# A change to a kernel

A Trainium2 kernel in raw Bass. Each change is traced through the code before it is run; then its result is given, and at the end why.

## The inputs

The reference program's inputs, by name, type and shape:

~~~text
L0_attn_hidden_states: float32 [16, 512, 256]
L0_attn_mu0: float32 [256]
L0_attn_W_x0: float32 [160, 256]
L0_attn_W_x2: float32 [256, 160]
L0_attn_x_bias: float32 [5, 256]
L0_attn_W_r: float32 [128, 256]
L0_attn_W_w1: float32 [64, 256]
L0_attn_W_w2: float32 [128, 64]
L0_attn_b_w2: float32 [128]
L0_attn_W_k: float32 [128, 256]
L0_attn_W_v: float32 [256, 256]
L0_attn_W_g: float32 [256, 256]
L0_attn_bonus: float32 [4, 32]
L0_attn_gn_weight: float32 [256]
L0_attn_gn_bias: float32 [256]
L0_attn_W_o: float32 [256, 256]
L0_ffn_w1: float32 [1024, 256]
L0_ffn_b1: float32 [1024]
L0_ffn_w2: float32 [256, 1024]
L0_ffn_b2: float32 [256]
~~~

## The kernel

This version passes the check below. Parts that the changes do not touch are left out, as marked.

~~~python
from contextlib import ExitStack
import concourse.bass as bass
from concourse import mybir
ALU = mybir.AluOpType
ACT = mybir.ActivationFunctionType
AX_X = mybir.AxisListType.X
F32 = mybir.dt.float32
F16 = mybir.dt.float16
U8 = mybir.dt.uint8
P = 128
LN_EPS = 1e-5
GN_EPS = 1e-5
def rwkv6_gated_ffn(nc, x, mu0, wx0, wx2, x_bias, wr, ww1, ww2, b_w2, wk, wv, wg, bonus,
                    gn_w, gn_b, wo, w1_rows, w1_cols, b1, w2_rows, w2_cols, b2,
                    ident, level_masks, head_ones, out):
    B, T, HID = x.shape
    HB = HID // P
    C = T // P
    NH = head_ones.shape[1]
    DK = P // NH
    DV = wv.shape[2] // NH
    VD = NH * DV
    NMU = x_bias.shape[2]
    R = wx0.shape[2] // 8
    GLR = ww2.shape[0] // 2
    MT = w1_rows.shape[1]
    Q = P // 2
    L = Q.bit_length() - 1
    HALF = Q // 2
    NQ = T // Q
    CH = C * NH
    HC = C // 2
    HT = HC * P
    HG = HC * NH
    HP = NH // 2
    BANK = 512
    MW, MR, MK, MV, MG = 1, 0, 2, 3, 4
    ORDER = (MW, MR, MK, MV, MG)
    with ExitStack() as ctx:
        def sb(name, shape, dt):
            return ctx.enter_context(nc.sbuf_tensor(name, shape, dt))
        def sem(name):
            return ctx.enter_context(nc.semaphore(name))
        front_ps = ctx.enter_context(nc.psum_tensor("front_ps", [P, 2 * 512], F32))
        back_ps = ctx.enter_context(nc.psum_tensor("back_ps", [P, 2 * 512], F32))
        hid_ps = ctx.enter_context(nc.psum_tensor("hid_ps", [P, 2, T], F32))
        ffn_ps = ctx.enter_context(nc.psum_tensor("ffn_ps", [P, HB, T], F32))
        mu0_s = sb("mu0_s", [P, HB], F32)
# ... lines 49 to 69 left out
        b2_s = sb("b2_s", [P, HB], F32)
        alpha1 = sb("alpha1", [P, MT], F32)
        alpha2 = sb("alpha2", [P, HB], F32)
        sign1 = sb("sign1", [P, HB, MT * P], F16)
        sign2 = sb("sign2", [P, MT, HID], F16)
        ident_s = sb("ident_s", [P, P], F32)
        ident_q = sb("ident_q", [P, Q], F32)
        masks_s = sb("masks_s", [P, L, HALF], U8)
        ones_s = sb("ones_s", [P, NH], F32)
        xt = sb("xt", [P, C, HID], F32)
        stats = sb("stats", [P, C, 6], F32)
        meanvar = sb("meanvar", [P, C, 2], F32)
        var_eps = sb("var_eps", [P, C], F32)
        rstd = sb("rstd", [P, C], F32)
        minus_half = sb("minus_half", [P, CH], F32)
        xnT = sb("xnT", [P, HB, T + 1], F32)
        xh = sb("xh", [P, HB, T], F16)
        xl = sb("xl", [P, HB, T], F16)
        delta = sb("delta", [P, HB, T], F32)
        y0 = sb("y0", [P, HB, T], F32)
# ... lines 90 to 107 left out
        zh = sb("zh", [P, HB, T], F32)
        gate = sb("gate", [P, HB, T], F32)
        xres = sb("xres", [P, C, HID], F32)
        RK = sb("RK", [P, 2, T], F32)
        Dw = [dF] + [sb(f"D{l}", [P, T >> l], F32) for l in range(1, L + 1)]
        zd = sb("zd", [P, T], F32)
        p0 = sb("p0", [P, CH], F32)
        Rx = sb("Rx", [P, 2, NQ * NH * HALF], F32)
        PT = sb("PT", [P, CH, Q], F32)
        Kt = sb("Kt", [P, C, P], F32)
        vf = sb("vf", [P, C, VD], F32)
        St = sb("St", [P, NQ - 1, DV], F32)
        Sx = sb("Sx", [P, NQ - 1, HP, DV], F32)
# ... lines 121 to 138 left out
        zeros_ready = sem("zeros_ready")
# ... lines 140 to 143 left out
        setup_dve = sem("setup_dve")
# ... lines 145 to 152 left out
        xnT_psum = sem("xnT_psum")
        xnT_ready = sem("xnT_ready")
        xh_ready = sem("xh_ready")
        xl_ready = sem("xl_ready")
        delta_ready = sem("delta_ready")
        y0_ready = sem("y0_ready")
# ... lines 159 to 169 left out
        mus_psum = sem("mus_psum")
        yt_ready = sem("yt_ready")
# ... lines 172 to 194 left out
        gate_ready = sem("gate_ready")
        xres_loaded = sem("xres_loaded")
        rk_taken = sem("rk_taken")
        zd_ready = sem("zd_ready")
        D_ready = sem("D_ready")
        diag_psum = sem("diag_psum")
        p0_ready = sem("p0_ready")
        diag_done = sem("diag_done")
        rx_ready = sem("rx_ready")
        lev_psum = sem("lev_psum")
        sel_done = sem("sel_done")
        r_upd = sem("r_upd")
        k_upd = sem("k_upd")
# ... lines 208 to 214 left out
        o_psum = [sem(f"o_psum{b}") for b in range(2)]
# ... lines 216 to 230 left out
        def wait(eng, s, value):
            if not (isinstance(value, int) and value <= 0):
                eng.wait_ge(s, value)
        def blocks(ap, half, m):
            return ap.rearrange("p (b two m) -> p b two m", two=2, m=m)[:, :, half, :]
        def decay_of(l, half):
            m = 1 << l
            return Dw[l][:, :].rearrange("p (b two) -> p b two", two=2)[:, :, half:half + 1]\
                .to_broadcast([P, T // (2 * m), m])
        def rows(eng, body):
            body((1, 0, 0), None, None)
            body((2, 1, 1), (1, 0, 0), None)
            body((3, 2, 2), (2, 1, 1), (1, 0, 0))
            with eng.Fori(2, B - 1) as i:
                before = eng.snap(i - 1)
                here = eng.snap(i + 0)
                after = eng.snap(i + 1)
                last = eng.snap(i + 2)
                body((last, after, after), (after, here, here), (here, before, before))
            body(None, (B, B - 1, B - 1), (B - 1, B - 2, B - 2))
            body(None, None, (B, B - 1, B - 1))
        def held(eng, value):
            if not isinstance(value, int):
                eng.lower_val(value)
            return value
        def later(row):
            return None if row and isinstance(row[2], int) and row[2] == 0 else row
        def do(step, row, *args):
            if row:
                step(*row, *args)
        block = ctx.enter_context(nc.Block())
        @block.sync
        def _(sp):
            def load_x(n, p, i):
                wait(sp, xnT_psum, p)
                sp.dma_start(xt[:, :, :], x_tok[i]).then_inc(x_loaded, 16)
            def load_residual(n, p, j):
                wait(sp, stored, 16 * p)
                sp.dma_start(xres[:, :, :], x_tok[j]).then_inc(xres_loaded, 16)
            def stack(n, p, _):
                sp.wait_ge(xph_ready, n)
                wait(sp, mus_psum, NMU * p)
                for row, k in enumerate((MR, MK, MV, MG)):
                    for q in range(4):
                        if row == 0 and q == 2:
                            sp.wait_ge(xpl_ready, n)
                        part = (xph, xph, xpl, xpl)[q]
                        sp.dma_start(xps[R * q:R * q + R, k, :], part[R * row:R * row + R, :])\
                            .then_inc(xps_loaded[k], 16)
            def store(n, p, j):
                for b in range(2):
                    sp.wait_ge(out_ready[b], n)
                sp.dma_start(out_tok[j], xres[:, :, :]).then_inc(stored, 16)
            load_x(1, 0, 0)
            for dst, src in first_loads:
                sp.dma_start(dst[:], src).then_inc(first_loaded, 16)
            for dst, src in loads:
                sp.dma_start(dst if dst is masks_f else dst[:], src).then_inc(const_loaded, 16)
            def body(A, F, K):
                do(stack, F)
                do(load_x, later(A))
                do(load_residual, K)
                do(store, K)
            rows(sp, body)
            sp.wait_ge(stored, 16 * B)
        @block.scalar
        def _(act):
            act.dma_start(w1_rows_s, w1_rows).then_inc(ffn_w_loaded, 16)
            act.dma_start(w2_rows_s, w2_rows).then_inc(ffn_w_loaded, 16)
            act.dma_start(w1_cols_s, w1_cols).then_inc(ffn_w_loaded, 16)
            act.dma_start(w2_cols_s, w2_cols).then_inc(ffn_w_loaded, 16)
            front_halves = front_ps[:, :].rearrange("p (a t) -> p a t", a=HB)
            hid_halves = hid_ps[:, :, :]
            def x_out(n, p, _):
                act.wait_ge(xnT_psum, n)
                wait(act, y_ready, NMU * p)
                act.activation(xnT[:, :, 1:T + 1], hid_halves, ACT.Copy).then_inc(xnT_ready, 1)
            def x_high(n, p, _):
                act.wait_ge(xnT_psum, n)
                wait(act, hid_psum, MT * p)
                act.activation(xh[:, :, :], hid_halves, ACT.Copy).then_inc(xh_ready, 1)
            def gelu(n, p, _, m):
                if m == 0 and isinstance(p, int) and p == 0:
                    act.wait_ge(alphas_ready, 1)
                act.wait_ge(hid_psum, MT * p + m + 1)
                wait(act, ffn2_done, MT * p + max(m - 1, 0))
                wait(act, hl_ready, MT * p + max(m - 1, 0))
                for dst, done in ((hh, hh_ready), (hf, gelu_done)):
                    act.activation(dst[:, m % 2, :], hid_ps[:, m % 2, :], ACT.Gelu,
                                   bias=b1_s[:, m:m + 1], scale=alpha1[:, m:m + 1]).then_inc(done, 1)
# ... lines 321 to 333 left out
            def xpw_tanhs(n, p, _):
                act.wait_ge(xpw_psum, n)
                wait(act, mus_psum, NMU * (p - 1) + 1)
                act.activation(xps[:, MW, :], front_ps[:, 0:T], ACT.Tanh).then_inc(xpw_high, 1)
                wait(act, xpw_ready, p)
                act.activation(xpt[:, 0, :], front_ps[:, 0:T], ACT.Tanh).then_inc(xpw_tanh, 1)
            def xp_tanhs(n, p, _):
                act.wait_ge(xp_psum, n)
                for k in (MR, MK, MV, MG):
                    wait(act, xps_loaded[k], 64 * p)
                act.activation(xph[:, :], front_ps[:, T:2 * T], ACT.Tanh).then_inc(xph_ready, 1)
                wait(act, xpl_ready, p)
                act.activation(xpt[:, 1, :], front_ps[:, T:2 * T], ACT.Tanh).then_inc(xp_tanh, 1)
            def y0_high(n, p, _):
                act.wait_ge(y0_ready, n)
                wait(act, xp_psum, p)
                act.activation(y0h[:, :, :], y0[:, :, :], ACT.Copy).then_inc(y0h_ready, 1)
            def w_tanh(n, p, _):
                act.wait_ge(w1_psum, n)
                wait(act, w2_psum, p)
                act.activation(wst[:, :], front_ps[:, 0:T], ACT.Tanh).then_inc(wsth_ready, 1)
                wait(act, wst_ready, p)
                act.activation(wt[:, :], front_ps[:, 0:T], ACT.Tanh).then_inc(wt_ready, 1)
            def decay(n, p, _):
                act.wait_ge(w2_psum, n)
                act.activation(ew[:, :], front_ps[:, 0:T], ACT.Exp, bias=bw2_s[:, 0:1])\
                    .then_inc(ew_ready, 1)
                act.wait_ge(ew_ready, n)
                wait(act, r_upd, L * (p - 1) + 1)
                wait(act, k_upd, L * (p - 1) + 1)
                wait(act, D_ready, L * (p - 1) + 1)
                act.activation(dF[:, :], ew[:, :], ACT.Exp, scale=-1.0).then_inc(d_ready, 1)
            def r_out(n, p, _):
                act.wait_ge(r_psum, n)
                wait(act, zd_ready, p)
                act.activation(rkF[:, 0, :], front_ps[:, T:2 * T], ACT.Copy).then_inc(r_ready, 1)
            def k_out(n, p, _):
                act.wait_ge(k_psum, n)
                act.activation(rkF[:, 1, :], front_ps[:, 0:T], ACT.Copy).then_inc(k_ready, 1)
            def v_out(n, p, _):
                act.wait_ge(v_psum, n)
                wait(act, o_psum[1], p)
                act.activation(vf[:, :, :].rearrange("p a b -> p (a b)"), front_ps[:, :], ACT.Copy)\
                    .then_inc(v_ready, 1)
            def g_tanh(n, p, _):
                act.wait_ge(g_psum, n)
                wait(act, sg_ready, p)
                act.activation(tg[:, :, :], front_halves, ACT.Tanh, scale=0.5).then_inc(tg_ready, 1)
            def kt_out(n, p, _):
                act.wait_ge(kt_psum, n)
                wait(act, u_psum, p)
                act.activation(Kt[:, :, :].rearrange("p c k -> p (c k)"), back_ps[:, 0:C * P], ACT.Copy)\
                    .then_inc(kt_ready, 1)
            def o_square(n, p, _, b):
                act.wait_ge(o_psum[b], n)
                wait(act, oT_psum[b], p)
                act.activation(on[:, b * HG:(b + 1) * HG, :].rearrange("p a b -> p (a b)"),
                               back_ps[:, b * BANK:(b + 1) * BANK], ACT.Square).then_inc(osq_ready[b], 1)
            def o_affine(n, p, _, a):
                act.wait_ge(oT_psum[a], n)
                for m in range(HB):
                    wait(act, s_psum[m], p)
                act.activation(og[:, a, :], back_ps[:, a * BANK:(a + 1) * BANK], ACT.Identity,
                               bias=gnb_s[:, a:a + 1], scale=gnw_s[:, a:a + 1]).then_inc(oT_ready[a], 1)
            def z_out(n, p, _):
                act.wait_ge(ffn2_done, MT * n)
                wait(act, gate_ready, p)
                for a in range(HB):
                    last = act.activation(zh[:, a, :], ffn_ps[:, a, :], ACT.Identity,
                                          bias=b2_s[:, a:a + 1], scale=alpha2[:, a:a + 1])
                last.then_inc(zh_ready, 1)
            def z_tanh(n, p, _):
                act.wait_ge(zh_ready, n)
                for b in range(2):
                    wait(act, sgt_ready[b], p)
                act.activation(gate[:, :, :], zh[:, :, :], ACT.Tanh).then_inc(tz_ready, 1)
            x_out(1, 0, 0)
            x_high(1, 0, 0)
            y0_high(1, 0, 0)
            act.wait_ge(ffn_w_loaded, 64)
            act.activation(w1_rows_s, w1_rows_s, ACT.Abs).then_inc(abs_done, 1)
            act.activation(w2_rows_s, w2_rows_s, ACT.Abs).then_inc(abs_done, 1)
            act.activation(sign1[:, :, :].rearrange("p a b -> p (a b)"), w1_cols_s, ACT.Sign)
            act.activation(sign2[:, :, :].rearrange("p a b -> p (a b)"), w2_cols_s, ACT.Sign)\
                .then_inc(sign_done, 1)
            act.wait_ge(setup_dve, 1)
            act.wait_ge(setup_pool, 1)
            def body(A, F, K):
                do(expand, K, 5)
                do(gelu, F, 5)
                do(k_out, F)
                do(kt_out, K)
                do(gelu, F, 6)
                do(gelu, F, 7)
                do(o_square, K, 0)
                do(o_square, K, 1)
                do(v_out, F)
                do(x_out, later(A))
                do(x_high, later(A))
                do(expand, F, 0)
                do(o_affine, K, 1)
                do(o_affine, K, 0)
                do(g_tanh, F)
                do(y0_high, later(A))
                do(gelu, A, 0)
                do(gelu, A, 1)
                do(z_out, F)
                do(z_tanh, F)
                do(xp_tanhs, A)
                do(xpw_tanhs, A)
                do(gelu, A, 2)
                do(expand, F, 1)
                do(gelu, A, 3)
                do(expand, F, 2)
                do(expand, F, 3)
                do(w_tanh, A)
                do(gelu, A, 4)
                do(expand, F, 4)
                do(decay, A)
                do(r_out, A)
            rows(act, body)
        @block.gpsimd
        def _(pool):
            pool.memset(Sx[:, :, :, :], 0.0)
            pool.memset(xnT[:, :, 0:1], 0.0)
            pool.memset(minus_half[:, :], -0.5).then_inc(zeros_ready, 1)
            def k_step(n, p, _, l):
                m = 1 << l
                pool.wait_ge(lev_psum, L * p + l + 1)
                if l:
                    pool.wait_ge(k_upd, L * p + l)
                    pool.wait_ge(D_ready, L * p + l)
                else:
                    pool.wait_ge(rk_taken, n)
                    pool.wait_ge(d_ready, n)
                early = blocks(RK[:, 1, :], 0, m)
                pool.tensor_tensor(early, early, decay_of(l, 1), ALU.mult).then_inc(k_upd, 1)
            def h_low(n, p, _, m):
                pool.wait_ge(gelu_done, MT * p + m + 1)
                wait(pool, ffn2_done, MT * p + max(m - 1, 0))
                pool.tensor_tensor(hl[:, m % 2, :], hf[:, m % 2, :], hh[:, m % 2, :], ALU.subtract)\
                    .then_inc(hl_ready, 1)
            def mix_sum(n, p, _, o):
                pool.wait_ge(yt_ready, NMU * p + o + 1)
                used = (w1_psum, r_psum, k_psum, v_psum, g_psum)
                wait(pool, used[o - 2], n) if o >= 2 else wait(pool, used[4 - o], p)
                pool.tensor_tensor(yy[:, o % 2, :].rearrange("p (a t) -> p a t", a=HB),
                                   yt[:, o % 2, :].rearrange("p (a t) -> p a t", a=HB),
                                   xnT[:, :, 1:T + 1], ALU.add).then_inc(y_ready, 1)
            def ln_power(n, p, _):
                pool.wait_ge(ln_var, n)
                wait(pool, xn_ready, p)
                pool.tensor_tensor(rstd[:, :], var_eps[:, :], minus_half[:, 0:C], ALU.pow)\
                    .then_inc(ln_rstd, 1)
            def diagonal_in(n, p, _):
                pool.wait_ge(p0_ready, n)
                wait(pool, o_psum[1], p)
                pool.tensor_tensor(PT[:, :, :], ident_q[:, :].unsqueeze(1).to_broadcast([P, CH, Q]),
                                   p0[:, :].unsqueeze(2).to_broadcast([P, CH, Q]), ALU.mult)\
                    .then_inc(diag_done, 1)
            def x_low(n, p, _):
                pool.wait_ge(xnT_ready, n)
                pool.wait_ge(xh_ready, n)
                pool.tensor_tensor(xl[:, :, :], xnT[:, :, 1:T + 1], xh[:, :, :], ALU.subtract)\
                    .then_inc(xl_ready, 1)
            def o_power(n, p, _, b):
                half = slice(b * HG, (b + 1) * HG)
                pool.wait_ge(ss_eps_ready[b], n)
                wait(pool, on_ready[b], p)
                pool.tensor_tensor(rs[:, half], ss[:, half], minus_half[:, half], ALU.pow)\
                    .then_inc(rs_ready[b], 1)
            pool.wait_ge(zeros_ready, 1)
            ln_power(1, 0, 0)
            x_low(1, 0, 0)
            pool.wait_ge(sign_done, 1)
            pool.memset(Rx[:, :, :], 0.0).then_inc(setup_pool, 1)
            pool.wait_ge(setup_dve, 1)
            pool.wait_ge(alphas_ready, 1)
            def body(A, F, K):
                do(diagonal_in, K)
                do(k_step, K, 0)
                do(h_low, F, 2)
                do(k_step, K, 1)
                do(mix_sum, F, 0)
                do(mix_sum, F, 1)
                do(k_step, K, 2)
                do(h_low, F, 3)
                do(k_step, K, 3)
                do(h_low, F, 4)
                do(mix_sum, F, 2)
                do(ln_power, later(A))
                do(k_step, K, 4)
                do(k_step, K, 5)
                do(h_low, F, 5)
                do(mix_sum, F, 3)
                do(h_low, F, 6)
                do(mix_sum, F, 4)
                do(h_low, F, 7)
                do(o_power, K, 0)
                do(o_power, K, 1)
                do(x_low, later(A))
                do(h_low, A, 0)
                do(h_low, A, 1)
            rows(pool, body)
        @block.vector
        def _(dve):
            step = [0]
            def then(ins):
                step[0] += 1
                ins.then_inc(su, 1)
                dve.wait_ge(su, step[0])
            def ln_stats_step(n, p, _):
                dve.wait_ge(x_loaded, 16 * n)
                for c in range(C):
                    last = dve.bn_stats(stats[:, c, :], xt[:, c, :])
                last.then_inc(ln_stats, 1)
                dve.wait_ge(zeros_ready, 1)
                dve.wait_ge(ln_stats, n)
                for c in range(C):
                    last = dve.bn_aggr(meanvar[:, c, :], stats[:, c, :])
                last.then_inc(ln_aggr, 1)
                dve.wait_ge(ln_aggr, n)
                wait(dve, ln_rstd, p)
                dve.tensor_scalar(var_eps[:, :], meanvar[:, :, 1], LN_EPS, None, ALU.add)\
                    .then_inc(ln_var, 1)
            def ln_apply(n, p, _):
                dve.wait_ge(ln_rstd, n)
                for c in range(C):
                    last = dve.tensor_scalar(xt[:, c, :], xt[:, c, :], meanvar[:, c, 0:1],
                                             rstd[:, c:c + 1], ALU.subtract, ALU.mult)
                last.then_inc(xn_ready, 1)
            def shift(n, p, _):
                dve.wait_ge(xnT_ready, n)
                dve.tensor_tensor(delta[:, :, :], xnT[:, :, 0:T], xnT[:, :, 1:T + 1], ALU.subtract)\
                    .then_inc(delta_ready, 1)
            def first_mix(n, p, _):
                dve.wait_ge(delta_ready, n)
                for a in range(HB):
                    last = dve.scalar_tensor_tensor(y0[:, a, :], delta[:, a, :], mu0_s[:, a:a + 1],
                                                    xnT[:, a, 1:T + 1], ALU.mult, ALU.add)
                last.then_inc(y0_ready, 1)
            def y0_low(n, p, _):
                dve.wait_ge(y0h_ready, n)
                dve.wait_ge(y0_ready, n)
                wait(dve, xp_psum, p)
                dve.tensor_tensor(y0l[:, :, :], y0[:, :, :], y0h[:, :, :], ALU.subtract)\
                    .then_inc(y0l_ready, 1)
            def split_xpw(n, p, _):
                dve.wait_ge(xpw_tanh, n)
                dve.wait_ge(xpw_high, n)
                low = slice(2 * R, 4 * R)
                dve.tensor_tensor(xps[low, MW, :], xpt[low, 0, :], xps[low, MW, :], ALU.subtract)\
                    .then_inc(xpw_ready, 1)
            def split_xp(n, p, _):
                dve.wait_ge(xp_tanh, n)
                for k in (MR, MK, MV, MG):
                    wait(dve, xps_loaded[k], 64 * p)
                dve.wait_ge(xph_ready, n)
                dve.tensor_tensor(xpl[:, :], xpt[:, 1, :], xph[:, :], ALU.subtract)\
                    .then_inc(xpl_ready, 1)
            def mix(n, p, _, o):
                k = ORDER[o]
                dve.wait_ge(mus_psum, NMU * p + o + 1)
                wait(dve, y_ready, NMU * p + max(o - 1, 0))
                for a in range(HB):
                    last = dve.scalar_tensor_tensor(yt[:, o % 2, a * T:(a + 1) * T],
                                                    front_ps[:, a * T:(a + 1) * T], xb_s[:, a, k:k + 1],
                                                    delta[:, a, :], ALU.add, ALU.mult)
                last.then_inc(yt_ready, 1)
            def split_w(n, p, _):
                dve.wait_ge(wt_ready, n)
                dve.wait_ge(wsth_ready, n)
                dve.tensor_tensor(wst[GLR:P, :], wt[GLR:P, :], wst[GLR:P, :], ALU.subtract)\
                    .then_inc(wst_ready, 1)
            def g_silu(n, p, _):
                dve.wait_ge(tg_ready, n)
                for b in range(2):
                    wait(dve, og_ready[b], p)
                dve.scalar_tensor_tensor(sg[:, :, :], tg[:, :, :], 1.0,
                                         front_ps[:, :].rearrange("p (a t) -> p a t", a=HB),
                                         ALU.add, ALU.mult).then_inc(sg_ready, 1)
            def z_silu(n, p, _):
                dve.wait_ge(tz_ready, n)
                dve.scalar_tensor_tensor(gate[:, :, :], gate[:, :, :], 1.0, zh[:, :, :],
                                         ALU.add, ALU.mult).then_inc(gate_ready, 1)
            def take(n, p, _):
                dve.wait_ge(r_ready, n)
                dve.wait_ge(k_ready, n)
                wait(dve, o_psum[1], p)
                dve.tensor_copy(RK[:, :, :], rkF[:, :, :]).then_inc(rk_taken, 1)
            def bonus_in(n, p, _):
                dve.wait_ge(r_ready, n)
                dve.wait_ge(k_ready, n)
                wait(dve, diag_psum, p)
                dve.scalar_tensor_tensor(zd[:, :], rkF[:, 0, :], u_s[:, 0:1], rkF[:, 1, :],
                                         ALU.mult, ALU.mult).then_inc(zd_ready, 1)
            def decays(n, p, _, levels):
                for l in levels:
                    pair = Dw[l - 1][:, :].rearrange("p (b two) -> p b two", two=2)
                    if l > 1:
                        dve.wait_ge(D_ready, L * p + l - 1)
                    else:
                        dve.wait_ge(d_ready, n)
                        wait(dve, k_upd, L * p)
                    dve.tensor_tensor(Dw[l][:, :], pair[:, :, 0], pair[:, :, 1], ALU.mult)\
                        .then_inc(D_ready, 1)
            def diagonal_out(n, p, _):
                dve.wait_ge(diag_psum, n)
                wait(dve, diag_done, p)
                dve.tensor_copy(p0[:, :].rearrange("p (b g) -> p b g", b=2),
                                back_ps[:, :].rearrange("p (b x) -> p b x", b=2)[:, :, 0:CH // 2]).then_inc(p0_ready, 1)
            def select(n, p, _, l):
                m = 1 << l
                before = held(dve, L * p + l) if l else n
                made = held(dve, L * p + l + 1)
                dve.wait_ge(setup_dve, 1)
                dve.wait_ge(sel_done if l else diag_done, before)
                dve.wait_ge(lev_psum, made)
                dst = PT[:, :, :].rearrange("p g (b two m) -> p g b two m", two=2, m=m)[:, :, :, 1, :]
                src = back_ps[:, :].rearrange("p (g x) -> p g x", x=Q)[:, :, 0:HALF].rearrange("p g (b m) -> p g b m", m=m)
                msk = masks_s[:, l, :].rearrange("p (b m) -> p b m", m=m).unsqueeze(1)\
                    .to_broadcast([P, CH, HALF // m, m])
                dve.copy_predicated(dst, msk, src).then_inc(sel_done, 1)
            def r_step(n, p, _, l):
                m = 1 << l
                dve.wait_ge(rx_ready, L * p + l + 1)
                if l:
                    dve.wait_ge(D_ready, L * p + l)
                    dve.wait_ge(r_upd, L * p + l)
                else:
                    dve.wait_ge(rk_taken, n)
                    dve.wait_ge(d_ready, n)
                late = blocks(RK[:, 0, :], 1, m)
                dve.tensor_tensor(late, late, decay_of(l, 0), ALU.mult).then_inc(r_upd, 1)
# ... lines 668 to 679 left out
            def spread(n, p, _):
                dve.wait_ge(st_ready, (NQ - 1) * n)
                wait(dve, o_psum[1], p)
                for h in range(NH):
                    q = slice(DK * h, DK * h + DK)
                    last = dve.tensor_copy(Sx[q, :, h % HP, :], St[q, :, :])
                last.then_inc(sx_ready, 1)
            def o_variance(n, p, _, b):
                half = slice(b * HG, (b + 1) * HG)
                dve.wait_ge(osq_ready[b], n)
                dve.tensor_reduce(ss[:, half], on[:, half, :], AX_X, ALU.add).then_inc(ss_ready[b], 1)
                dve.wait_ge(ss_ready[b], n)
                dve.tensor_scalar(ss[:, half], ss[:, half], DV * GN_EPS, None, ALU.add)\
                    .then_inc(ss_eps_ready[b], 1)
            def o_normalise(n, p, _, b):
                half = slice(b * HG, (b + 1) * HG)
                dve.wait_ge(rs_ready[b], n)
                dve.tensor_tensor(on[:, half, :],
                                  back_ps[:, b * BANK:(b + 1) * BANK].rearrange("p (g v) -> p g v", v=DV),
                                  rs[:, half].unsqueeze(2).to_broadcast([P, HG, DV]), ALU.mult)\
                    .then_inc(on_ready[b], 1)
            def o_gate(n, p, _, a):
                dve.wait_ge(oT_ready[a], n)
                dve.wait_ge(sg_ready, n)
                dve.tensor_tensor(og[:, a, :], og[:, a, :], sg[:, a, :], ALU.mult).then_inc(og_ready[a], 1)
            def s_gate(n, p, _, m):
                dve.wait_ge(s_psum[m], n)
                dve.wait_ge(gate_ready, n)
                wait(dve, outT_psum[m], p)
                dve.tensor_tensor(sgt[:, m, :], back_ps[:, m * BANK:(m + 1) * BANK], gate[:, m, :], ALU.mult)\
                    .then_inc(sgt_ready[m], 1)
            def residual(n, p, _, m):
                chan = slice(m * P, (m + 1) * P)
                dve.wait_ge(outT_psum[m], n)
                dve.wait_ge(xres_loaded, 16 * n)
                dve.tensor_tensor(xres[:, :, chan],
                                  back_ps[:, m * BANK:(m + 1) * BANK].rearrange("p (c h) -> p c h", c=C),
                                  xres[:, :, chan], ALU.add).then_inc(out_ready[m], 1)
            ln_stats_step(1, 0, 0)
            ln_apply(1, 0, 0)
            dve.wait_ge(first_loaded, 16 * len(first_loads))
            shift(1, 0, 0)
            first_mix(1, 0, 0)
            dve.wait_ge(const_loaded, 16 * len(loads))
            full_masks = masks_f.rearrange("p (l k) -> p l k", k=P // 2)
            for j in range(2):
                half = slice(j * Q, (j + 1) * Q)
                dve.tensor_copy(masks_s[half, :, :], full_masks[half, 0:L, j * HALF:(j + 1) * HALF])
                dve.tensor_copy(ident_q[half, :], ident_s[half, half])
            then(dve.tensor_copy(wx0_h[:, :, :], wx0_f[:, :, :]))
# ... lines 730 to 754 left out
            def body(A, F, K):
                do(mix, F, 0)
                do(r_step, K, 1)
                do(select, K, 0)
                do(mix, F, 1)
                do(r_step, K, 2)
                do(select, K, 1)
                do(r_step, K, 3)
                do(decays, K, range(4, 7))
                do(split_w, F)
                do(mix, F, 2)
                do(select, K, 2)
                do(r_step, K, 4)
                do(ln_stats_step, later(A))
                do(select, K, 3)
                do(mix, F, 3)
                do(r_step, K, 5)
                do(select, K, 4)
                do(select, K, 5)
                do(z_silu, K)
                do(mix, F, 4)
                do(states, K)
                do(spread, K)
                do(ln_apply, later(A))
                do(decays, F, range(1, 4))
                do(o_variance, K, 0)
                do(o_variance, K, 1)
                do(take, F)
                do(bonus_in, F)
                do(o_normalise, K, 1)
                do(o_normalise, K, 0)
                do(shift, later(A))
                do(first_mix, later(A))
                do(o_gate, K, 1)
                do(o_gate, K, 0)
                do(g_silu, F)
                do(y0_low, later(A))
                do(r_step, F, 0)
                do(s_gate, K, 1)
                do(s_gate, K, 0)
                do(residual, K, 1)
                do(residual, K, 0)
                do(split_xpw, A)
                do(split_xp, A)
                do(diagonal_out, F)
            rows(dve, body)
        @block.tensor
        def _(pe):
            def mm(dst, pairs, start=True, stop=True):
                for k, (a, b) in enumerate(pairs):
                    last = pe.matmul(dst, a, b, start=start and k == 0, stop=stop and k == len(pairs) - 1,
                                     skip_group_check=True)
                return last
            def x_transpose(n, p, _):
                pe.wait_ge(xn_ready, n)
                wait(pe, gelu_done, MT * p)
                for c in range(C):
                    for a in range(HB):
                        last = pe.transpose(hid_ps[:, a, c * P:(c + 1) * P],
                                            xt[:, c, a * P:(a + 1) * P], ident_s[:, :])
                last.then_inc(xnT_psum, 1)
            def mix_rank(n, p, _):
                pe.wait_ge(y0l_ready, n)
                wait(pe, sg_ready, p)
                for k, done in ((0, xpw_psum), (1, xp_psum)):
                    cols = slice(k * P, (k + 1) * P)
                    mm(front_ps[:, k * T:(k + 1) * T],
                       [(w[:, a, cols], y[:, a, :]) for a in range(HB)
                        for w, y in ((wx0_h, y0h), (wx0_l, y0h), (wx0_h, y0l))]).then_inc(done, 1)
            def ffn1(n, p, _, m):
                if m == 0:
                    pe.wait_ge(xh_ready, n)
                    pe.wait_ge(xl_ready, n)
                wait(pe, gelu_done, MT * p + max(m - 1, 0))
                mm(hid_ps[:, m % 2, :], [(sign1[:, a, m * P:(m + 1) * P], part[:, a, :])
                                         for a in range(HB) for part in (xh, xl)]).then_inc(hid_psum, 1)
            def ffn2(n, p, _, m):
                if m == 0:
                    wait(pe, zh_ready, p)
                pe.wait_ge(hl_ready, MT * p + m + 1)
                for a in range(HB):
                    last = mm(ffn_ps[:, a, :], [(sign2[:, m, a * P:(a + 1) * P], part[:, m % 2, :])
                                                for part in (hh, hl)], start=m == 0, stop=m == MT - 1)
                last.then_inc(ffn2_done, 1)
            def mus(n, p, _, o):
# ... lines 840 to 855 left out
                for a in range(HB):
                    last = mm(front_ps[:, a * T:(a + 1) * T], [(wx2_s[:, k, a * P:(a + 1) * P], xps[:, k, :])])
                last.then_inc(mus_psum, 1)
            def project(dst, w, o):
                return mm(dst, [(w[:, a, :], yy[:, o % 2, a * T:(a + 1) * T]) for a in range(HB)])
            def w_rank(n, p, _):
                pe.wait_ge(yt_ready, NMU * p + 2)
                pe.wait_ge(y_ready, NMU * p + 1)
                project(front_ps[:, 0:T], ww1_s, 0).then_inc(w1_psum, 1)
            def w_proj(n, p, _):
                pe.wait_ge(yt_ready, NMU * p + 3)
                pe.wait_ge(wst_ready, n)
                mm(front_ps[:, 0:T], [(ww2_h[:, :], wst[:, :]), (ww2_l[:, :], wst[:, :])])\
                    .then_inc(w2_psum, 1)
            def r_proj(n, p, _):
                pe.wait_ge(y_ready, NMU * p + 2)
                project(front_ps[:, T:2 * T], wr_s, 1).then_inc(r_psum, 1)
            def k_proj(n, p, _):
                pe.wait_ge(yt_ready, NMU * p + 4)
                pe.wait_ge(y_ready, NMU * p + 3)
                project(front_ps[:, 0:T], wk_s, 2).then_inc(k_psum, 1)
            def v_proj(n, p, _):
                pe.wait_ge(yt_ready, NMU * p + 5)
                pe.wait_ge(y_ready, NMU * p + 4)
                for c in range(C):
                    last = mm(front_ps[:, c * VD:(c + 1) * VD],
                              [(yy[:, 1, a * T + c * P:a * T + (c + 1) * P], wv_s[:, a, :])
                               for a in range(HB)])
                last.then_inc(v_psum, 1)
            def g_proj(n, p, _):
                pe.wait_ge(v_ready, n)
                pe.wait_ge(y_ready, NMU * p + 5)
                for a in range(HB):
                    last = project(front_ps[:, a * T:(a + 1) * T], wg_s[:, :, a * P:(a + 1) * P], 4)
                last.then_inc(g_psum, 1)
# ... lines 891 to 903 left out
            def level(n, p, _, l):
                expanded = held(pe, L * p + l + 1)
                done = held(pe, L * p + l)
                pe.wait_ge(setup_dve, 1)
                pe.wait_ge(rx_ready, expanded)
                if l:
                    pe.wait_ge(k_upd, done)
                    pe.wait_ge(sel_done, done)
                else:
                    pe.wait_ge(rk_taken, n)
                    pe.wait_ge(p0_ready, n)
                for i in range(NQ):
                    c, j = i // 2, i % 2
                    for hp in range(2):
                        pair, g = slice(hp * Q, (hp + 1) * Q), hp * C * HP + c * HP
                        last = mm(back_groups[j * Q:(j + 1) * Q, g:g + HP, 0:HALF],
                                  [(RK[pair, 1, i * Q:(i + 1) * Q],
                                    Rx[pair, l % 2, i * HP * HALF:(i + 1) * HP * HALF])])
                last.then_inc(lev_psum, 1)
            def k_transpose(n, p, _):
                pe.wait_ge(k_upd, L * n)
                pe.wait_ge(sel_done, L * n)
                for c in range(C):
                    last = pe.transpose(back_ps[:, c * P:(c + 1) * P], RK[:, 1, c * P:(c + 1) * P],
                                        ident_s[:, :])
                last.then_inc(kt_psum, 1)
            def updates(n, p, _):
                taken = held(pe, L * n)
                pe.wait_ge(setup_dve, 1)
                pe.wait_ge(kt_ready, n)
                pe.wait_ge(v_ready, n)
# ... lines 935 to 971 left out
            def o_transpose(n, p, _, a):
                pe.wait_ge(on_ready[a], n)
                onf = on[:, :, :].rearrange("p (a c h) v -> p a c (h v)", a=HB, c=C)
                for c in range(C):
                    last = pe.transpose(back_ps[:, a * BANK + c * P:a * BANK + (c + 1) * P],
                                        onf[:, a, c, :], ident_s[:, :])
                last.then_inc(oT_psum[a], 1)
            def o_proj(n, p, _, m):
                for a in range(HB):
                    pe.wait_ge(og_ready[a], n)
                mm(back_ps[:, m * BANK:(m + 1) * BANK],
                   [(wo_s[:, a, m * P:(m + 1) * P], og[:, a, :]) for a in range(HB)]).then_inc(s_psum[m], 1)
            def s_transpose(n, p, _, m):
                pe.wait_ge(sgt_ready[m], n)
                for c in range(C):
                    last = pe.transpose(back_ps[:, m * BANK + c * P:m * BANK + (c + 1) * P],
                                        sgt[:, m, c * P:(c + 1) * P], ident_s[:, :])
                last.then_inc(outT_psum[m], 1)
# ... lines 990 to 994 left out
            def body(A, F, K):
                do(r_proj, F)
                do(level, K, 4)
                do(mus, F, 3)
                do(ffn2, F, 4)
                do(level, K, 5)
                do(k_proj, F)
                do(k_transpose, K)
                do(mus, F, 4)
                do(updates, K)
                do(ffn2, F, 5)
                do(ffn1, F, 7)
                do(v_proj, F)
                do(attend_states, K)
                do(attend, K, 0)
                do(attend, K, 1)
                do(ffn2, F, 6)
                do(x_transpose, later(A))
                do(ffn2, F, 7)
                do(g_proj, F)
                do(o_transpose, K, 1)
                do(ffn1, A, 0)
                do(o_transpose, K, 0)
                do(ffn1, A, 1)
                do(o_proj, K, 1)
                do(o_proj, K, 0)
                do(mix_rank, A)
                do(s_transpose, K, 1)
                do(s_transpose, K, 0)
                do(ffn1, A, 2)
                do(ffn2, A, 0)
                do(diagonal, F)
                do(ffn1, A, 3)
                do(level, F, 0)
                do(mus, A, 0)
                do(ffn2, A, 1)
                do(level, F, 1)
                do(ffn2, A, 2)
                do(mus, A, 1)
                do(ffn1, A, 4)
                do(ffn1, A, 5)
                do(w_rank, A)
                do(level, F, 2)
                do(mus, A, 2)
                do(level, F, 3)
                do(ffn1, A, 6)
                do(w_proj, A)
                do(ffn2, A, 3)
            rows(pe, body)
def _layouts(np, a):
    P_ = 128
    T_, R_, NH_, L_ = 512, 32, 4, 7
    HID_ = a["L0_attn_W_r"].shape[1]
    def cols(v):
        return v.reshape(-1, P_).T
    def lhsT(w):
        return w.T.reshape(-1, P_, w.shape[0]).transpose(1, 0, 2)
# ... lines 1052 to 1057 left out
    return {
# ... lines 1059 to 1061 left out
        "wx2": np.tile(a["L0_attn_W_x2"].reshape(HID_, 5, R_).transpose(2, 1, 0), (4, 1, 1)),
        "x_bias": a["L0_attn_x_bias"].reshape(5, -1, P_).transpose(2, 1, 0),
        "wr": lhsT(a["L0_attn_W_r"]),
        "ww1": np.tile(lhsT(a["L0_attn_W_w1"]), (1, 1, 2)),
        "ww2": np.tile(a["L0_attn_W_w2"].T, (2, 1)),
# ... lines 1067 to 1084 left out
def kernel(**inputs):
# ... lines 1086 to 1092 left out
    for name, a in laid.items():
        feed[f"in_{name}"] = a
        args[name] = nc.dram_tensor(f"in_{name}", a.shape, mybir.dt.from_np(a.dtype), kind="ExternalInput").ap()
    y = nc.dram_tensor("out_y", laid["x"].shape, F32, kind="ExternalOutput").ap()
# ... lines 1097 to 1100 left out
~~~

## The check

Each version is built for the chip and then run in the instruction-level simulator with its race detector on. The run must end, and the outputs must be finite and agree with the reference within bounds. A version can fail by a data race, a semaphore race, a deadlock, NaN or inf, wrong values, a read of memory that it has not written, or a refusal by the build. The simulator fills memory that was never written with NaN and refuses most reads of bytes that still belong to an earlier tile.

## Change 1, to the kernel above

~~~diff
--- before.py
+++ after.py
@@ -73,7 +73,7 @@
         sign1 = sb("sign1", [P, HB, MT * P], F16)
         sign2 = sb("sign2", [P, MT, HID], F16)
         ident_s = sb("ident_s", [P, P], F32)
-        ident_q = sb("ident_q", [P, Q], F32)
+        ident_q = sb("ident_q", [P, Q], U8)
         masks_s = sb("masks_s", [P, L, HALF], U8)
         ones_s = sb("ones_s", [P, NH], F32)
         xt = sb("xt", [P, C, HID], F32)
@@ -111,7 +111,6 @@
         RK = sb("RK", [P, 2, T], F32)
         Dw = [dF] + [sb(f"D{l}", [P, T >> l], F32) for l in range(1, L + 1)]
         zd = sb("zd", [P, T], F32)
-        p0 = sb("p0", [P, CH], F32)
         Rx = sb("Rx", [P, 2, NQ * NH * HALF], F32)
         PT = sb("PT", [P, CH, Q], F32)
         Kt = sb("Kt", [P, C, P], F32)
@@ -198,7 +197,6 @@
         zd_ready = sem("zd_ready")
         D_ready = sem("D_ready")
         diag_psum = sem("diag_psum")
-        p0_ready = sem("p0_ready")
         diag_done = sem("diag_done")
         rx_ready = sem("rx_ready")
         lev_psum = sem("lev_psum")
@@ -268,8 +266,10 @@
                 wait(sp, stored, 16 * p)
                 sp.dma_start(xres[:, :, :], x_tok[j]).then_inc(xres_loaded, 16)
             def stack(n, p, _):
+                held(sp, n)
+                used = held(sp, NMU * p)
+                wait(sp, mus_psum, used)
                 sp.wait_ge(xph_ready, n)
-                wait(sp, mus_psum, NMU * p)
                 for row, k in enumerate((MR, MK, MV, MG)):
                     for q in range(4):
                         if row == 0 and q == 2:
@@ -456,6 +456,7 @@
         def _(pool):
             pool.memset(Sx[:, :, :, :], 0.0)
             pool.memset(xnT[:, :, 0:1], 0.0)
+            pool.memset(PT[:, :, :], 0.0)
             pool.memset(minus_half[:, :], -0.5).then_inc(zeros_ready, 1)
             def k_step(n, p, _, l):
                 m = 1 << l
@@ -485,17 +486,6 @@
                 wait(pool, xn_ready, p)
                 pool.tensor_tensor(rstd[:, :], var_eps[:, :], minus_half[:, 0:C], ALU.pow)\
                     .then_inc(ln_rstd, 1)
-            def diagonal_in(n, p, _):
-                pool.wait_ge(p0_ready, n)
-                wait(pool, o_psum[1], p)
-                pool.tensor_tensor(PT[:, :, :], ident_q[:, :].unsqueeze(1).to_broadcast([P, CH, Q]),
-                                   p0[:, :].unsqueeze(2).to_broadcast([P, CH, Q]), ALU.mult)\
-                    .then_inc(diag_done, 1)
-            def x_low(n, p, _):
-                pool.wait_ge(xnT_ready, n)
-                pool.wait_ge(xh_ready, n)
-                pool.tensor_tensor(xl[:, :, :], xnT[:, :, 1:T + 1], xh[:, :, :], ALU.subtract)\
-                    .then_inc(xl_ready, 1)
             def o_power(n, p, _, b):
                 half = slice(b * HG, (b + 1) * HG)
                 pool.wait_ge(ss_eps_ready[b], n)
@@ -504,13 +494,11 @@
                     .then_inc(rs_ready[b], 1)
             pool.wait_ge(zeros_ready, 1)
             ln_power(1, 0, 0)
-            x_low(1, 0, 0)
             pool.wait_ge(sign_done, 1)
             pool.memset(Rx[:, :, :], 0.0).then_inc(setup_pool, 1)
             pool.wait_ge(setup_dve, 1)
             pool.wait_ge(alphas_ready, 1)
             def body(A, F, K):
-                do(diagonal_in, K)
                 do(k_step, K, 0)
                 do(h_low, F, 2)
                 do(k_step, K, 1)
@@ -531,7 +519,6 @@
                 do(h_low, F, 7)
                 do(o_power, K, 0)
                 do(o_power, K, 1)
-                do(x_low, later(A))
                 do(h_low, A, 0)
                 do(h_low, A, 1)
             rows(pool, body)
@@ -564,14 +551,18 @@
                 last.then_inc(xn_ready, 1)
             def shift(n, p, _):
                 dve.wait_ge(xnT_ready, n)
-                dve.tensor_tensor(delta[:, :, :], xnT[:, :, 0:T], xnT[:, :, 1:T + 1], ALU.subtract)\
+                dve.tensor_tensor(delta[:, :, :], xnT[:, :, 0:T], hid_ps[:, :, :], ALU.subtract)\
                     .then_inc(delta_ready, 1)
             def first_mix(n, p, _):
                 dve.wait_ge(delta_ready, n)
                 for a in range(HB):
                     last = dve.scalar_tensor_tensor(y0[:, a, :], delta[:, a, :], mu0_s[:, a:a + 1],
-                                                    xnT[:, a, 1:T + 1], ALU.mult, ALU.add)
+                                                    hid_ps[:, a, :], ALU.mult, ALU.add)
                 last.then_inc(y0_ready, 1)
+            def x_low(n, p, _):
+                dve.wait_ge(xh_ready, n)
+                dve.tensor_tensor(xl[:, :, :], hid_ps[:, :, :], xh[:, :, :], ALU.subtract)\
+                    .then_inc(xl_ready, 1)
             def y0_low(n, p, _):
                 dve.wait_ge(y0h_ready, n)
                 dve.wait_ge(y0_ready, n)
@@ -637,11 +628,14 @@
                         wait(dve, k_upd, L * p)
                     dve.tensor_tensor(Dw[l][:, :], pair[:, :, 0], pair[:, :, 1], ALU.mult)\
                         .then_inc(D_ready, 1)
-            def diagonal_out(n, p, _):
+            def diagonal_put(n, p, _):
                 dve.wait_ge(diag_psum, n)
-                wait(dve, diag_done, p)
-                dve.tensor_copy(p0[:, :].rearrange("p (b g) -> p b g", b=2),
-                                back_ps[:, :].rearrange("p (b x) -> p b x", b=2)[:, :, 0:CH // 2]).then_inc(p0_ready, 1)
+                wait(dve, o_psum[1], p)
+                dst = PT[:, :, :].rearrange("p (b g) m -> p b g m", b=2)
+                src = back_ps[:, :].rearrange("p (b x) -> p b x", b=2)[:, :, 0:CH // 2].unsqueeze(3)\
+                    .to_broadcast([P, 2, CH // 2, Q])
+                msk = ident_q[:, :].unsqueeze(1).unsqueeze(1).to_broadcast([P, 2, CH // 2, Q])
+                dve.copy_predicated(dst, msk, src).then_inc(diag_done, 1)
             def select(n, p, _, l):
                 m = 1 << l
                 before = held(dve, L * p + l) if l else n
@@ -720,6 +714,7 @@
             dve.wait_ge(first_loaded, 16 * len(first_loads))
             shift(1, 0, 0)
             first_mix(1, 0, 0)
+            x_low(1, 0, 0)
             dve.wait_ge(const_loaded, 16 * len(loads))
             full_masks = masks_f.rearrange("p (l k) -> p l k", k=P // 2)
             for j in range(2):
@@ -785,6 +780,7 @@
                 do(o_normalise, K, 0)
                 do(shift, later(A))
                 do(first_mix, later(A))
+                do(x_low, later(A))
                 do(o_gate, K, 1)
                 do(o_gate, K, 0)
                 do(g_silu, F)
@@ -796,7 +792,7 @@
                 do(residual, K, 0)
                 do(split_xpw, A)
                 do(split_xp, A)
-                do(diagonal_out, F)
+                do(diagonal_put, F)
             rows(dve, body)
         @block.tensor
         def _(pe):
@@ -823,8 +819,9 @@
                         for w, y in ((wx0_h, y0h), (wx0_l, y0h), (wx0_h, y0l))]).then_inc(done, 1)
             def ffn1(n, p, _, m):
                 if m == 0:
-                    pe.wait_ge(xh_ready, n)
+                    pe.wait_ge(xnT_ready, n)
                     pe.wait_ge(xl_ready, n)
+                    pe.wait_ge(y0_ready, n)
                 wait(pe, gelu_done, MT * p + max(m - 1, 0))
                 mm(hid_ps[:, m % 2, :], [(sign1[:, a, m * P:(m + 1) * P], part[:, a, :])
                                          for a in range(HB) for part in (xh, xl)]).then_inc(hid_psum, 1)
@@ -868,6 +865,7 @@
                 mm(front_ps[:, 0:T], [(ww2_h[:, :], wst[:, :]), (ww2_l[:, :], wst[:, :])])\
                     .then_inc(w2_psum, 1)
             def r_proj(n, p, _):
+                pe.wait_ge(yt_ready, NMU * p + 3)
                 pe.wait_ge(y_ready, NMU * p + 2)
                 project(front_ps[:, T:2 * T], wr_s, 1).then_inc(r_psum, 1)
             def k_proj(n, p, _):
@@ -911,7 +909,7 @@
                     pe.wait_ge(sel_done, done)
                 else:
                     pe.wait_ge(rk_taken, n)
-                    pe.wait_ge(p0_ready, n)
+                    pe.wait_ge(diag_done, n)
                 for i in range(NQ):
                     c, j = i // 2, i % 2
                     for hp in range(2):
~~~

### Trace

**Step 1. Hunks in order.**
- `ident_q` becomes U8, and `p0` and `p0_ready` are deleted.
- `stack` waits for `mus_psum` before `xph_ready`, and both values go through `held`.
- Pool gains a memset of `PT`, and loses `diagonal_in` and `x_low` with their calls.
- DVE `shift` and `first_mix` read `hid_ps` (two banks) instead of `xnT[:, :, 1:T+1]`. `x_low` is new on DVE, from `hid_ps` and `xh` into `xl`.
- `diagonal_out` becomes `diagonal_put`: a predicated copy from `back_ps` into `PT`, incrementing `diag_done`.
- `ffn1` at m=0 waits for `xnT_ready`, `xl_ready` and `y0_ready`; the `xh_ready` wait is gone.
- `r_proj` gains a wait on `yt_ready`, and `level` 0 waits for `diag_done`.

**Step 2. Shapes and operands of `diagonal_put`.** T=512, NH=4, C=4, so CH=16 and Q=64. `dst` is `PT` as [128,2,8,64]. `src` takes columns 0:8 of each 512-column bank, repeated 64 times. `msk` is [128,64] repeated over 2 and 8. All three agree at [128,2,8,64]. Group b*8+g matches the former `p0` column order. The source is PSUM fp32, the mask is U8 as in `select`, and the destination is SBUF: one PSUM tensor input, which VectorE may read. `dve.tensor_copy(ident_q[half, :], ident_s[half, half])` turns 1.0 and 0.0 into 1 and 0.

**Step 3. Does `PT` keep stale or unwritten off-diagonal values?** The old multiply rewrote all 64 columns for every row; the new copy writes only the diagonal. Row 1 starts from the Pool memset of zero. `select` writes through the same six masks in every row. For row 2, a position under some level mask holds row 1's value until that level's `select` replaces it; a position under no mask remains zero. `copy_predicated` itself does not combine old and new values, so at `sel_done` = 6n the contents are the same as after a full clear. `k_transpose` waits for `sel_done` L*n ahead of the attend calls, so PE consumes `PT` after all six.

**Step 4. Order of the `PT` memset.** It is followed by `pool.memset(minus_half...).then_inc(zeros_ready, 1)`. GpSimd's cores each take instructions in FIFO order, and the last memset completes only when every core has written its share, so each core has by then passed its `PT` share. DVE executes `dve.wait_ge(zeros_ready, 1)` in `ln_stats_step(1, 0, 0)`, long before `diagonal_put`. No NaN reaches `PT`.

**Step 5. Reuse across rows.** For n=1, p=0 there is no old user. For n=2, `wait(dve, o_psum[1], p)` asks for 1, after `attend` of row 1. A middle row n waits for n-1. For n=B it waits for B-1, and `attend(K, 1)` of that same trip supplies it. `select` 0 waits for `diag_done` >= n, and `level` 0 waits for it before overwriting the diagonal columns of `back_ps`. `diagonal` itself is left out; the put waits for `diag_psum` n exactly as the old copy did.

**Step 6. Waits lost from Pool.** `diagonal_in` carried `p0_ready` n and `o_psum[1]` p. The next call, `k_step` 0, writes `RK[:,1,:]` after `lev_psum` L*p+1, `rk_taken` n and `d_ready` n. `level` 0 had waited for `diag_done`, and `take` for `o_psum[1]` p, so both facts are still implied. The old `x_low` carried `xnT_ready` and `xh_ready`. `mix_sum` still reads `xnT`, but its `yt_ready` comes from `mix`, which follows `shift` and its `xnT_ready` wait.

**Step 7. Does `ffn1` overwrite `hid_ps` too soon?** It no longer waits for `xh_ready` directly. However, `x_low` waits for `xh_ready` n, and PE waits for `xl_ready` n, so the ACT read and the `xh` write are both complete. `xnT_ready` covers `x_out`; `y0_ready` covers `first_mix`; `first_mix` had waited for `delta_ready`, covering `shift`. All readers of both banks finish before ffn1 m=0, and m=1 is later on PE. Old `xl` is also safe: `x_high` waits for `hid_psum` MT*p (0, 8, ..., 8(B-1)), the last previous reader.

**Step 8. Values from the new source.** `x_out` copies fp32 `hid_ps` into fp32 `xnT` columns 1:513. The direct reads therefore have the same values, while the shifted operand still includes zero column 0. Each new DVE operation has only one PSUM tensor input.

**Step 9. Can ACT and DVE read one bank together?** ACT issues `x_out`, then `x_high`, over both `hid_ps` banks. `shift` waits only for `xnT_ready` n, which `x_out` posts. Nothing orders `shift` or `first_mix` against `x_high`; only `x_low` waits for `xh_ready`. The overlap is possible for rows 1 through B. The Trainium skill's PSUM page says that ScalarE-read with VectorE-read on one bank and quadrant raises `PSUM_COLLISION` on silicon and can return wrong data. This is a real hardware hazard. Neither access is a write, so it is not an ordinary memory race; whether the simulator's detector reports read against read is not shown by the lines.

**Step 10. Progress.** In a trip DVE does `o_normalise` 1, 0, `shift`, `first_mix`, `x_low`, then `o_gate`. PE has already issued `x_transpose(A)` and `g_proj(F)` when `ffn1(A,0)` waits. ACT reaches `x_out` and `x_high` before `o_affine`. `x_low` needs only `xh_ready`, and the earlier `o_normalise` steps need Pool results, not `ffn1(A,0)`. No new cycle appears. `diagonal_put` stands where the old copy stood; its `o_psum[1]` was posted before PE's `diagonal(F)`.

**Step 11. Remaining waits.** In `stack`, p=0 yields an omitted `mus_psum` wait; p=1 yields 5, and later rows 5p. `xph_ready` still precedes every DMA, so swapping two monotone waits changes nothing. `r_proj` wants `yt_ready` 5p+3: 3 for row 1, 8 for row 2, 5B-2 for the last. `w_proj` of the same row already waited for that value on PE, so the line cannot add a cycle. `ffn1`'s `y0_ready` comes from `first_mix`, before `x_low`.

**Step 12. Space and hidden places.** `ident_q` shrinks, `p0` disappears, and no buffer is added. The bodies of `expand`, `states`, `updates`, `attend`, `attend_states`, `diagonal` and `mus` are wholly or partly absent, so they decide nothing here.

**Step 13. Weighing.** Data order, values and progress close on printed lines. The riskiest new access is `shift` and `first_mix` reading `hid_ps` beside `x_high`. Its overwrite hazard is closed by `pe.wait_ge(y0_ready, n)` and `pe.wait_ge(xl_ready, n)`; its read-read bank overlap is not closed. With no unordered write found, a pass in the simulator is the likelier forecast, and a reported bank conflict is the principal alternative.

Verdict before the run: it passes the check (chance of passing: 64 in 100).

### Result

The version failed with a data race.

~~~text
PsumBankConflict: PSUM bank conflict (core 0): DVE READ(hid_ps) and the earlier Activation READ(hid_ps) both use PSUM bank 4, partitions 0-31, and nothing orders them: the earlier instruction is Activation instruction #6 and engine DVE is only synchronized with Activation instructions through #5.
Prior Instruction I-206 : ACT Activation wait:S[xnT_psum]>=1 out=[dt.float16@xh_set:[[1024, 128], [1, 1024]]] in=[dt.float32@hid_ps_set:[[1024, 128], [1, 1024]], 0, 1, 0] func=ActivationFunctionType.Copy  update:S[xh_ready]++1
Current Instruction I-1199 : DVE TensorTensor wait:S[xnT_ready]>=1 out=[dt.float32@delta_set:[[1024, 128], [1, 1024]]] in=[dt.float32@xnT_set:[[1026, 128], [513, 2], [1, 512]], dt.float32@hid_ps_set:[[1024, 128], [1, 1024]]] op=AluOpType.subtract  update:S[delta_ready]++1
~~~

## Trying a fix

Step 9 found this fault. Activation #6 is `x_high`, reading `hid_ps` in bank 4; DVE's `shift` has waited only for `xnT_ready` >= 1, which covers #5, `x_out`. The new `hid_ps` operand needs `xh_ready` n before `shift`; waiting there also covers `first_mix`.

~~~diff
--- before.py
+++ after.py
@@ -552,4 +552,5 @@
             def shift(n, p, _):
                 dve.wait_ge(xnT_ready, n)
+                dve.wait_ge(xh_ready, n)
                 dve.tensor_tensor(delta[:, :, :], xnT[:, :, 0:T], hid_ps[:, :, :], ALU.subtract)\
                     .then_inc(delta_ready, 1)
~~~

With `xh_ready` n, every DVE read of `hid_ps` follows both ACT copies; the next ACT reader, `gelu`, follows `ffn1`, which waits for `y0_ready` and `xl_ready`. No cycle appears: `x_high` stands right behind `x_out` and needs only `hid_psum` MT*p, implied by `gelu_done` before `x_transpose`. The remaining risk is a second conflict, perhaps on `back_ps` around `diagonal_put`, whose neighbours are partly left out; its waits match the old copy, so a pass is likely. Chance of passing: 88 in 100.

The patched version passed the check.

The pass confirms that `xh_ready` n in `shift` closes the conflict; the version was not run on a chip. It cures the fault and keeps the whole change, giving up any overlap of `x_high` with `shift`. The forecast errs twice. "its waits match the old copy": `diagonal_out` waited for `diag_done` p, `diagonal_put` for `o_psum[1]` p. "needs only `hid_psum` MT*p": `x_high` also waits for `xnT_psum` n, as `x_out` does.

## Why change 1 failed

The deciding rule is stated by the message and by the Trainium skill's PSUM page: two engines may not use one bank and quadrant at once, reads against reads included. In the passing kernel `shift` and `first_mix` took `xnT[:, :, 1:T + 1]` from SBUF, and `x_low` on Pool read no PSUM. That page reports `PSUM_COLLISION`, status 1004 and wrong read data for such an overlap, so a chip would likely be harmed too (not run).

The trace in hindsight. Step 9 found the exact pair: "Nothing orders `shift` or `first_mix` against `x_high`". It then left the verdict open with "Neither access is a write, so it is not an ordinary memory race". The result shows that the check reports two unordered reads of one PSUM bank and fails the version for a data race, and the PSUM page cited in the same step counts read against read. Step 13 went wrong by ranking the pass higher on "no unordered write found", although a write is not required. The missing order was one wait: the patched version adds `xh_ready` n to `shift` and passes. Step 7's ordering of PE's overwrite is sound but answers a different question. Step 11's count of 5B-2 for the last `yt_ready` value holds.

To carry over. When a change moves an operand from an SBUF copy back to the PSUM source, list every access by another engine to that bank and quadrant, read or write, and find the wait that orders each one against the new read, since read against read there is also a conflict.
